# A change to a kernel

A Trainium2 kernel in raw Bass. Each change is traced through the code before it is run; then its result is given, and at the end why.

## The inputs

From the reference program:

~~~python
kernel_name = 'mk_macaron_d1_jaxref_r4_d1dc18'
~~~

The reference program's inputs, by name, type and shape:

~~~text
L0_attn_x: float32 [16, 512, 256]
L0_attn_Wq: float32 [256, 256]
L0_attn_bq: float32 [256]
L0_attn_Wk: float32 [256, 256]
L0_attn_bk: float32 [256]
L0_attn_Wv: float32 [256, 256]
L0_attn_bv: float32 [256]
L0_attn_Wo: float32 [256, 256]
L0_attn_bo: float32 [256]
L0_ffn_sim_matrix: float32 [256, 16]
L0_ffn_gates: float32 [16]
L0_ffn_q_proj: float32 [16, 256, 64]
L0_ffn_k_proj: float32 [16, 256, 64]
L0_ffn_v_proj: float32 [16, 256, 64]
L0_ffn_o_proj: float32 [16, 64, 256]
~~~

## The kernel

This version passes the check below. Parts that the changes do not touch are left out, as marked.

~~~python
from contextlib import ExitStack
import concourse.bass as bass
from concourse import mybir
F32 = mybir.dt.float32
BF16 = mybir.dt.bfloat16
ALU = mybir.AluOpType
ACT = mybir.ActivationFunctionType
ds = bass.ds
P = 128
NB, T, D = 16, 512, 256
KC = D // P
TPB = T // P
TILES = NB * TPB
H, HD = 16, D // 16
HG = 4
GROUPS = H // HG
E, ED = 16, 64
QKV = 3 * ED
TOPK = 31
ROUNDS = (TOPK + 7) // 8
LAST = TOPK - 8 * (ROUNDS - 1) - 1
TH = 8 * (ROUNDS - 1) + LAST
PASSES = 2 * ROUNDS - 1
GANG = 8
LIGHT = (1, 3, 5,)
FOUND = 8 * (ROUNDS - 1)
ORDER = [(p, i, k) for p in range(GANG // 2) for k in range(PASSES) for i in range(2) if k < PASSES - 2 or 2 * p + i not in LIGHT]
STEEP = 2.0 ** 80
LOWER = 2.0 ** 40
STEEPER = 2.0 ** 110
MASKED = -1.0e30
BIG = 3.0e38
CTXW = HG * (HD + 1)
SPAN = 64
UNITS, PAIRS, QUADS = SPAN, SPAN // 2, SPAN // 4
TILE = SPAN // TPB
RING = 16
HALF = RING // 2
RINGX = 7
FIRST, LOOP, FINAL = -2, (2, 13), 17
TURN = 2
SC, EV, TOP, OUTS, GAP, TR, PTE, PV, CT, CTT, CTX = 2, 3, 4, 10, 11, 16, 17, 18, 19, 20, 21
LOW, LCOPY, LTOP, LPICK, LTH = 6, 6, 8, 9, 10
AT = {
    "a": {k: v - 2 * TILE for k, v in {
        "ctx_rec": 69, "ctx_norm": 71, "ctxT": 72, "x": 74, "x_mean": 75, "x_sq": 76, "x_rstd": 77, "h": 78,
        "hT": 79, "h_rinv": 79, "lg": 81, "shift": 82, "top": 83, "pair": 84, "repl": 85, "gate": 87,
        "gate_exp": 88, "gate_em": 89, "gate_sum": 90, "rw": 91, "rwT": 92, "rw_st": 93, "hs": 96, "qkv": 104,
        "qkT": 105, "sc": 107, "sc_max": 107, "sc_nmax": 109, "sc_exp": 110, "sc_rec": 111, "sc_norm": 112,
        "pT": 114, "rb2": 110, "attT": 116, "mix": 117, "y": 119, "out": 120,
    }.items()},
    "b": {k: v - SPAN for k, v in {
        "x_ld": -51, "x_sum": -48, "x_mean": -47, "x_sq": -46, "x_rstd": -45, "h": -44, "hT": -43, "h_rinv": -43,
        "lg": -41, "shift": -40, "top": -39, "pair": -38, "repl": -37, "gate": -34, "gate_exp": -33,
        "gate_em": -32, "gate_sum": -31, "rw": -30, "rwT": -29, "rw_st": -28, "hs": -24, "qkv": -16, "qkT": -15,
        "sc": -14, "sc_max": -13, "sc_nmax": -11, "sc_exp": -10, "sc_rec": -9, "sc_norm": -8, "pT": -6,
        "rb2": -10, "attT": -4, "mix": -3, "y": 0, "y_mean": 2, "y_sq": 3, "y_rstd": 4, "y_norm": 5, "xn": 8,
    }.items()},
}
PROJ = {"Q0": 57 - SPAN, "K0": 59 - SPAN, "V0": 61 - SPAN, "V1": 62 - SPAN, "Q1": 68 - SPAN, "K1": 70 - SPAN}
VMOVE = 7
FILLS = {
    "a": {k: (AT["a"][k], TILE, TILES) for k in ("ctxT", "x", "hT", "lg", "rwT", "qkT", "sc", "pT", "attT", "y")},
    "b": {k: (AT["b"][k], TILE, TILES) for k in ("hT", "lg", "rwT", "qkT", "sc", "pT", "attT", "y", "xn")}
    | {k: (s, SPAN, NB) for k, s in PROJ.items()},
}
CHUNKS = {(n, c): (AT[n]["hs"] + 2 * c, TILE, TILES) for n in "ab" for c in range(4)}
GROUPED = {n: (AT[n]["qkv"], TILE, TILES) for n in "ab"}
MIXES = {n: (AT[n]["mix"], TILE, TILES) for n in "ab"}
class Window:
    def __init__(self, v, lo, hi, turn=1, ahead=0):
        self.v, self.lo, self.hi, self.turn, self.ahead = v, lo, hi, turn, ahead
    def count(self, k, c):
        return self.v * (self.turn * k) + (self.ahead * k + c) if k else c
def due(w, j, slot, period, total):
    if (j - slot) % period:
        return None
    k, c = SPAN // period, (j - slot) // period
    lo, hi = k * w.lo + c, k * w.hi + c
    if hi < 0 or lo >= total:
        return None
    assert 0 <= lo and hi < total
    return w.count(k, c), c
SOON = {"SC": {0: -4, 1: 1, 2: 7, 3: 10}, "EV": {0: -3, 1: 2, 2: 8, 3: 11},
        "TOP": {0: -3, 1: -2, 2: 2, 3: 4, 4: 8, 5: 10, 6: 13, 7: 15}}
def soon(w, j, key, slot, period, total):
    k = SPAN // period
    if w.lo == w.hi:
        for n, at in SOON[key].items():
            if w.lo * SPAN + j == at:
                return n, n - k * w.lo
    at = due(w, j, slot, period, total)
    return None if at and w.lo == w.hi and at[0] in SOON[key] else at
def earlier(w, j, events):
    k_all = c_all = 0
    for slot, period, total in events:
        k, c = SPAN // period, -((slot - j) // period)
        lo, hi = k * w.lo + c, k * w.hi + c
        if hi <= 0:
            continue
        if lo >= total:
            c_all += total
        elif w.lo == w.hi:
            c_all += min(max(lo, 0), total)
        else:
            assert 0 <= lo and hi <= total
            k_all, c_all = k_all + k, c_all + c
    return w.count(k_all, c_all)
def passed(w, c, k):
    p, i = c % GANG // 2, c % 2
    return w.count(SPAN // GANG * len(ORDER), c // GANG * len(ORDER) + ORDER.index((p, i, k)) + 1)
def light(w, j, slot):
    for k, u in enumerate(LIGHT):
        if at := due(w, j, slot + u // 2 * 2, GANG, SPAN // GANG * NB):
            n, c = at
            return n * len(LIGHT) + k, c * len(LIGHT) + k, GANG * c + u
    return None
def fill(n, w, j):
    return earlier(w, j, FILLS[n].values())
def build(nc, x, wqk, bqk, wv, bv, wo, bo, sim, gates, wf, wof, out):
    with ExitStack() as ctx:
        def sb(name, *shape, dtype=F32):
            return ctx.enter_context(nc.sbuf_tensor(name, list(shape), dtype))
        def bank(name):
            return ctx.enter_context(nc.psum_tensor(name, [P, 512], F32))
        def sem(name):
            return ctx.enter_context(nc.semaphore(name))
# ... lines 128 to 150 left out
        QT = sb("QT", P, 2, 2, T)
        KT = sb("KT", P, 2, T)
        V = sb("V", P, TPB, H, 2 * HD)
        Vst = sb("Vst", P, TPB, D)
        S = sb("S", P, RING, T)
        W = sb("W", P, 2, T)
        M8 = sb("M8", P, RING, 8 * ROUNDS)
        OUT = sb("OUT", P, HALF, T, dtype=BF16)
        LM = sb("LM", P, 2, T, dtype=BF16)
        XL = sb("XL", P, 2, T)
# ... lines 161 to 173 left out
        ctxT = sb("ctxT", P, KC, P)
        x1r = sb("x1r", P, RINGX * D)
        RB = sb("RB", P, 2, 4, P)
        HS = sb("HS", P, 2, 4, KC, P)
# ... lines 178 to 180 left out
        xn = sb("xn", P, D)
        smy, mny, vsy, vey, rstdy, nmry = (sb(n, P, 1) for n in ("smy", "mny", "vsy", "vey", "rstdy", "nmry"))
        class Job:
            def __init__(self, n):
                self.n = n
                self.at = AT[n]
                self.x = sb(f"x_{n}", P, TPB, D)
                self.h = sb(f"h_{n}", P, D)
                self.junk = sb(f"junk_{n}", P, D)
                self.hT = sb(f"hT_{n}", P, 2, KC * P)
                self.Lr, self.L, self.R, self.fb, self.fb2, self.pos, self.mk, self.RL, self.eg, self.em, self.rw = (
                    sb(f"{k}_{n}", P, E) for k in ("Lr", "L", "R", "fb", "fb2", "pos", "mk", "RL", "eg", "em", "rw"))
                self.v8 = sb(f"v8_{n}", P, 8)
                self.mr8 = sb(f"mr8_{n}", P, 8)
                (self.sm, self.mn, self.vs, self.ve, self.rstd, self.nmr, self.ss, self.sg, self.rinv, self.na,
                 self.nv, self.gs, self.rgs, self.mxr, self.nm, self.rs, self.rrs) = (
                    sb(f"{k}_{n}", P, 1) for k in ("sm", "mn", "vs", "ve", "rstd", "nmr", "ss", "sg", "rinv", "na",
                                                   "nv", "gs", "rgs", "mxr", "nm", "rs", "rrs"))
                self.rwT = sb(f"rwT_{n}", E, P)
                self.qk = sb(f"qk_{n}", P, 2 * ED)
                self.v = sb(f"v_{n}", P, TPB, 2, ED)
                self.qT = sb(f"qT_{n}", ED, P)
                self.kT = sb(f"kT_{n}", ED, T)
                self.Sr = sb(f"Sr_{n}", P, T)
                self.PTf = sb(f"PTf_{n}", P, T)
                self.attT = sb(f"attT_{n}", P, P)
                self.rows = nc.dram_tensor(f"rows_{n}", (2, E, P), F32, kind="Internal").ap()
                self.F = bank(f"pF{n}")
                self.sem = {k: sem(f"{k}_{n}") for k in (
                    "full", "read", "x_in", "x_sum", "x_mean", "x_sq", "x_eps", "x_rstd", "x_bias", "h_norm", "h_sq",
                    "h_guard", "h_rinv", "shift", "top", "pair", "repl", "gate", "gate_exp", "gate_em", "gate_sum",
                    "gate_rec", "rw", "rw_st", "sc_max", "sc_nmax", "sc_exp", "sc_rec", "sc_norm")}
# ... lines 213 to 221 left out
        LD_ATT = 5 * GROUPS + 4
# ... lines 223 to 234 left out
        s_hs, s_qk, s_qr, s_rb2, s_mix, s_yd = (sem(n) for n in ("s_hs", "s_qk", "s_qr", "s_rb2", "s_mix", "s_yd"))
        block = ctx.enter_context(nc.Block())
        def wait(eng, s, v):
            if not isinstance(v, int) or v > 0:
                eng.wait_ge(s, v)
        def held(eng, s, v):
            wait(eng, s, v)
            eng.sem_inc(s_passed[eng.engine], 1)
        def emit(eng, slot):
            for i in range(FIRST, LOOP[0]):
                for j in range(SPAN):
                    slot(Window(i, i, i), j)
            with eng.Fori(LOOP[0] // TURN, (LOOP[1] + 1) // TURN) as i:
                for a in range(TURN):
                    for j in range(SPAN):
                        slot(Window(i, LOOP[0] + a, LOOP[1] + 1 - TURN + a, TURN, a), j)
            for i in range(LOOP[1] + 1, FINAL + 1):
                for j in range(SPAN):
                    slot(Window(i, i, i), j)
        def tile(J, key, w, j, ahead=0):
            return due(w, j + ahead, J.at[key], TILE, TILES) if key in J.at else None
        def chunk_no(w, j):
            return earlier(w, j, CHUNKS.values())
        def at_proj(key, w, j):
            return due(w, j, PROJ[key], SPAN, NB)
        def at_end(J, key, t):
            if not isinstance(t, int) or key in ("x_rstd", "h_rinv", "y_rstd"):
                return False
            if J.n == "b":
                return t < TPB
            return t >= TILES - (3 if key in ("hs", "sc_nmax", "sc_rec", "mix") else 2)
        def power(eng, ns, src, v1, v2, op1, op2, guarded, out, exponent, guard_ready, out_ready, t):
            ops = (op1,) if op2 is None else (op1, op2)
            ns.tensor_scalar(guarded[:], src[:], v1, v2, *ops).then_inc(guard_ready, 1)
            eng.wait_ge(guard_ready, t + 1)
            ns.tensor_tensor(out[:], guarded[:], exponent[:, 0:1], ALU.pow).then_inc(out_ready, 1)
        def inverse(ends, out, of):
            if ends:
                return nc.vector.reciprocal(out[:], of[:])
            return nc.gpsimd.tensor_tensor(out[:], of[:], minus_one[:, 0:1], ALU.pow)
        def layer(eng, ns, J, w, j, ends):
            q = J.sem
            def mine(key, ahead=0):
                at = tile(J, key, w, j, ahead)
                return at if at and at_end(J, key, at[0]) == ends else None
            if at := mine("ctx_norm"):
                t, c = at
                eng.wait_ge(q["ctx_rec"], t + 1)
                src = ctxr[:, c % 2, :, :].rearrange("p g (h e) -> p g h e", h=HG)
                ns.tensor_tensor(ctxn[:], src[:, :, :, 0:HD],
                                        crec[:].unsqueeze(3).broadcast_to([P, GROUPS, HG, HD]), ALU.mult
                                        ).then_inc(q["ctx_norm"], 1)
            if at := mine("x_mean"):
                t, c = at
                if J.n == "b":
                    held(eng, q["x_sum"], t + 1)
                else:
                    held(eng, q["read"], fill("a", w, j + J.at["x"] - J.at["x_mean"]) + 1)
                ns.tensor_scalar(J.mn[:], J.sm[:], -1.0 / D, None, ALU.mult).then_inc(q["x_mean"], 1)
            if at := mine("x_rstd"):
                t, c = at
                held(eng, q["x_sq"], t + 1)
                power(eng, ns, J.vs, 1.0 / D, 1e-5, ALU.mult, ALU.add, J.ve, J.rstd, minus_half, q["x_eps"], q["x_rstd"], t)
                held(eng, q["x_rstd"], t + 1)
                ns.tensor_scalar(J.nmr[:], J.mn[:], J.rstd[:], None, ALU.mult).then_inc(q["x_bias"], 1)
            if at := mine("h_rinv"):
                t, c = at
                held(eng, q["h_sq"], t + 1)
                power(eng, ns, J.ss, 1e-24, None, ALU.max, None, J.sg, J.rinv, minus_half, q["h_guard"], q["h_rinv"], t)
            if at := mine("shift"):
                t, c = at
                eng.wait_ge(q["read"], fill(J.n, w, j + J.at["lg"] - J.at["shift"]) + 1)
                ns.tensor_tensor(J.L[:], J.Lr[:], sig[:], ALU.subtract).then_inc(q["shift"], 1)
            if at := mine("pair"):
                t, c = at
                held(eng, q["top"], t + 1)
                ns.tensor_copy(J.mr8[:, 0:2], J.v8[:, 0:2]).then_inc(q["pair"], 1)
            if at := mine("gate"):
                t, c = at
                g = q["gate"]
                if ends:
                    wait(eng, g, 7 * t)
                eng.wait_ge(q["repl"], t + 1)
                ns.tensor_tensor(J.fb[:], J.R[:], J.L[:], ALU.subtract).then_inc(g, 1)
                ns.tensor_scalar(J.na[:], J.v8[:, 0:1], 0.0, None, ALU.is_le).then_inc(g, 1)
                ns.tensor_scalar(J.pos[:], J.L[:], 0.0, None, ALU.is_gt).then_inc(g, 1)
                ns.tensor_scalar(J.RL[:], J.L[:], 0.0, None, ALU.max).then_inc(g, 1)
                ns.tensor_scalar(J.nv[:], J.v8[:, 0:1], 0.0, -1.0, ALU.max, ALU.mult).then_inc(g, 1)
                held(eng, g, 7 * t + 5)
# ... lines 324 to 326 left out
            if at := mine("gate_em"):
                t, c = at
                eng.wait_ge(q["gate_exp"], t + 1)
                ns.tensor_tensor(J.em[:], J.eg[:], J.mk[:], ALU.mult).then_inc(q["gate_em"], 1)
            if at := mine("rw"):
                t, c = at
                held(eng, q["gate_sum"], t + 1)
                inverse(ends, J.rgs, J.gs).then_inc(q["gate_rec"], 1)
                held(eng, q["gate_rec"], t + 1)
                ns.tensor_scalar(J.rw[:], J.em[:], J.rgs[:], None, ALU.mult).then_inc(q["rw"], 1)
            for k in range(4):
                if at := mine("hs", -2 * k):
                    t, c = at
                    m = chunk_no(w, j)
                    chunks = [ev for key, ev in CHUNKS.items() if key[1] % 2 == k % 2]
                    eng.wait_ge(s_rb[k % 2], 16 * earlier(w, j, chunks) + 16)
                    wait(eng, s_qk, m - 1)
                    if ends or isinstance(m, int) and m == 4 * TPB:
                        wait(eng, s_hs, m)
                    ns.tensor_tensor(
                        HS[:, k % 2, :, :, :],
                        J.hT[:, c % 2, :].rearrange("p (k t) -> p k t", k=KC).unsqueeze(1).broadcast_to([P, 4, KC, P]),
                        RB[:, k % 2, :, :].unsqueeze(2).broadcast_to([P, 4, KC, P]), ALU.mult).then_inc(s_hs, 1)
            if at := mine("sc_nmax"):
                t, c = at
                held(eng, q["sc_max"], t + 1)
                ns.tensor_scalar(J.nm[:], J.mxr[:], -ED ** -0.5, None, ALU.mult).then_inc(q["sc_nmax"], 1)
            if at := mine("sc_rec"):
                t, c = at
                held(eng, q["sc_exp"], t + 1)
                inverse(ends, J.rrs, J.rs).then_inc(q["sc_rec"], 1)
            if at := mine("mix"):
                t, c = at
                n = earlier(w, j, MIXES.values())
                eng.wait_ge(q["read"], fill(J.n, w, j + J.at["attT"] - J.at["mix"]) + 1)
                eng.wait_ge(s_rb2, 32 * n + 32)
                wait(eng, s_yd, n)
                ns.tensor_tensor(mixT[:], J.attT[:].unsqueeze(1).broadcast_to([P, 8, P]), RB2[:], ALU.mult
                                        ).then_inc(s_mix, 1)
            if at := mine("y_mean"):
                t, c = at
                held(eng, q["read"], fill("b", w, j + J.at["y"] - J.at["y_mean"]) + 1)
                ns.tensor_scalar(mny[:], smy[:], -1.0 / D, None, ALU.mult).then_inc(q["y_mean"], 1)
            if at := mine("y_rstd"):
                t, c = at
                held(eng, q["y_sq"], t + 1)
                power(eng, ns, vsy, 1.0 / D, 1e-5, ALU.mult, ALU.add, vey, rstdy, minus_half, q["y_eps"], q["y_rstd"], t)
                held(eng, q["y_rstd"], t + 1)
                ns.tensor_scalar(nmry[:], mny[:], rstdy[:], None, ALU.mult).then_inc(q["y_bias"], 1)
        x_t = x.rearrange("b (n p) d -> (b n) p d", p=P)
        out_t = out.rearrange("b (n p) d -> (b n) p d", p=P)
        @block.sync
        def _(sp):
# ... lines 380 to 406 left out
            def ffn(J, w, j):
# ... lines 408 to 413 left out
                        sp.dma_start(J.x[:, c % TPB, :], x_t[ds(t, 1)].rearrange("a p d -> (a p) d")).then_inc(q["x_in"], 16)
                if at := tile(J, "rw_st", w, j):
                    t, c = at
                    held(sp, q["read"], fill(J.n, w, j + J.at["rwT"] - J.at["rw_st"]) + 1)
                    if not (isinstance(t, int) and t < 2):
                        held(sp, s_mix, earlier(w, j + J.at["mix"] - J.at["rw_st"] - 2 * TILE, MIXES.values()) + 1)
                    sp.dma_start(J.rows[c % 2], J.rwT[:]).then_inc(q["rw_st"], 16)
                for k in range(4):
                    if at := tile(J, "hs", w, j, 3 - 2 * k):
                        t, c = at
                        held(sp, q["rw_st"], 16 * t + 16)
                        held(sp, s_hs, chunk_no(w, j + 3) - 1)
# ... lines 426 to 430 left out
                if at := tile(J, "rb2", w, j):
                    t, c = at
                    held(sp, q["rw_st"], 16 * t + 16)
                    held(sp, s_mix, earlier(w, j, MIXES.values()))
                    pairs = J.rows[c % 2].rearrange("(c o) t -> o c t", o=2)
                    for o in range(2):
                        sp.dma_start(RB2[o * ED:(o + 1) * ED, :, :], pairs[o].partition_broadcast(ED)
                                     ).then_inc(s_rb2, 16)
                if at := tile(J, "out", w, j):
                    t, c = at
                    held(sp, q["read"], fill("a", w, j + J.at["y"] - J.at["out"]) + 1)
                    sp.dma_start(out_t[ds(t, 1)].rearrange("a p d -> (a p) d"), y[:]).then_inc(q["out_st"], 16)
            def slot(w, j):
                for n in "ab":
                    ffn(jobs[n], w, j)
            emit(sp, slot)
            sp.wait_ge(jobs["a"].sem["out_st"], 16 * TILES)
        @block.tensor
        def _(pe):
# ... lines 450 to 458 left out
            def turn_bias():
                pe.wait_ge(s_ld_wo, 64)
                for c in range(KC):
                    nc.tensor.matmul(pO[0:1, 0:D], bv_col[:, c:c + 1], wo_sb[:, c, :], start=c == 0, stop=False)
                nc.tensor.matmul(pO[0:1, 0:D], ones[0:1, 0:1], bo_row[:, 0, :], start=False, stop=True).then_inc(s_bop, 1)
            def ffn(J, w, j):
                q, F = J.sem, J.F
                n = fill(J.n, w, j)
                if at := tile(J, "ctxT", w, j):
# ... lines 468 to 484 left out
                if at := tile(J, "hT", w, j):
# ... lines 486 to 491 left out
                if at := tile(J, "lg", w, j):
# ... lines 493 to 498 left out
                if at := tile(J, "rwT", w, j):
                    t, c = at
                    wait(pe, q["read"], n)
                    pe.wait_ge(q["rw"], t + 1)
                    nc.tensor.transpose(F[0:E, 0:P], J.rw[:], ident[:]).then_inc(q["full"], 1)
                if at := tile(J, "qkT", w, j):
                    t, c = at
                    wait(pe, q["read"], n)
                    held(pe, s_qr, earlier(w, j, GROUPED.values()))
                    for k in range(2):
                        mm = nc.tensor.transpose(F[0:ED, k * P:(k + 1) * P], J.qk[:, k * ED:(k + 1) * ED], ident[:])
                    mm.then_inc(q["full"], 1)
                if at := tile(J, "sc", w, j):
# ... lines 512 to 517 left out
                if at := tile(J, "pT", w, j):
                    t, c = at
                    wait(pe, q["read"], n)
                    pe.wait_ge(q["sc_norm"], t + 1)
                    for k in range(c % TPB + 1):
                        mm = nc.tensor.transpose(F[:, k * P:(k + 1) * P], J.Sr[:, k * P:(k + 1) * P], ident[:])
                    mm.then_inc(q["full"], 1)
                if at := tile(J, "attT", w, j):
# ... lines 526 to 531 left out
                if at := tile(J, "y", w, j, 1):
                    t, c = at
                    if isinstance(t, int) and (J.n, t) == ("b", 0):
                        pe.wait_ge(s_half, 1)
                    wait(pe, q["read"], fill(J.n, w, j + 1))
                    pe.wait_ge(s_mix, earlier(w, j + 1, MIXES.values()))
                    for k in range(4):
                        nc.tensor.matmul(F[:, 0:D], mixT[:, k, :], wof_sb[:, k, :], start=k == 0, stop=False)
                if at := tile(J, "y", w, j):
# ... lines 541 to 546 left out
                if at := tile(J, "xn", w, j):
# ... lines 548 to 553 left out
            def project(w, j):
                q, F = jobs["b"].sem, jobs["b"].F
                for c in range(2):
                    for i, key in enumerate((f"Q{c}", f"K{c}")):
                        if not at_proj(key, w, j):
                            continue
                        wait(pe, q["read"], fill("b", w, j))
                        for k in range(KC):
                            mm = nc.tensor.matmul(F[:], wqk_sb[:, i * KC + k, c * P:(c + 1) * P], xnT[:, k, :],
                                                  start=k == 0, stop=k == KC - 1)
                        mm.then_inc(q["full"], 1)
                    if at_proj(f"V{c}", w, j):
                        wait(pe, q["read"], fill("b", w, j))
                        for m in range(2):
                            for k in range(KC):
# ... lines 569 to 572 left out
            def scores(n, c):
                m, g = c % QUADS // GROUPS, c % GROUPS
                for h in range(HG):
                    r = 32 * h
                    nc.tensor.matmul(pST[h][:], QT[r:r + 32, g // 2, g % 2, m * P:(m + 1) * P], KT[r:r + 32, g // 2, :],
                                     start=True, stop=True).then_inc(s_sc, 1)
            def group(J, w, j):
                for k in range(4):
                    if at := tile(J, "hs", w, j, -1 - 2 * k):
                        t, c = at
                        if k == 0:
                            wait(pe, s_qr, earlier(w, j, GROUPED.values()))
                        if isinstance(t, int) and (J.n, t) == ("b", 0):
                            pe.wait_ge(s_ld_wf[k], 16)
                        pe.wait_ge(s_hs, chunk_no(w, j))
                        for e in range(4):
                            for i in range(KC):
                                at = (4 * k + e) * QKV
                                mm = nc.tensor.matmul(pQ[:, 0:QKV], HS[:, k % 2, e, i, :], wf_sb[:, i, at:at + QKV],
                                                      start=k + e + i == 0, stop=(k, e, i) == (3, 3, 1))
                        mm.then_inc(s_qk, 1)
            def slot(w, j):
                for n in "ab":
                    ffn(jobs[n], w, j)
                if (w.lo, j) == (-1, 0):
                    turn_bias()
                    pe.wait_ge(s_ld_att, 16 * LD_ATT)
                project(w, j)
                if at := due(w, j, TR, 4, QUADS * NB):
                    n, c = at
                    pe.wait_ge(s_ev, w.count(SPAN, 4 * (c + 4)) if w.lo != w.hi else min(4 * (n + 4), UNITS * NB))
                    for h in range(HG):
                        pe.wait_ge(s_gap, w.count(SPAN, 4 * c + h + 1))
                        r = (4 * c + h) % RING
                        for k in range(TPB):
                            keys = slice(k * P, (k + 1) * P)
                            nc.tensor.matmul(pST[h][:, keys], S[:, r, keys], ident[:], is_transpose=True,
                                             start=True, stop=False)
                            mm = nc.tensor.matmul(pST[h][:, keys], OUT[:, r % HALF, keys], steep[:], start=False, stop=True)
                        mm.then_inc(s_pt, 1)
                if at := due(w, j, CTT, 4, QUADS * NB):
                    n, c = at
                    pe.wait_ge(s_oc, n + 1)
                    nc.tensor.transpose(pO[:, P:2 * P], cT[:], ident[:]).then_inc(s_ot, 1)
                if at := soon(w, j, "SC", SC, 4, QUADS * NB):
                    n, c = at
                    if c % QUADS in (0, 2):
                        key = "K0" if c % QUADS == 0 else "K1"
                        sl = PROJ[key] + (c - c % QUADS) * 4
                        pe.wait_ge(jobs["b"].sem["read"], fill("b", w, sl) + 1)
                    wait(pe, s_ev, w.count(SPAN, 4 * c))
                    wait(pe, s_pe, w.count(SPAN, 4 * (c - 3)))
                    scores(n, c)
                if at := due(w, j, PV, 4, QUADS * NB):
                    n, c = at
                    g = c % GROUPS
                    if c % QUADS < GROUPS:
                        pe.wait_ge(s_vm, w.count(GROUPS, c // QUADS * GROUPS + g + 1))
                    wait(pe, s_o, n)
                    pe.wait_ge(s_pe, w.count(SPAN, 4 * (c + 1)))
                    for k in range(TPB):
                        for h in range(HG):
                            mm = nc.tensor.matmul(pO[32 * h:32 * h + 32, 0:P], V[:, k, HG * g + h, :],
                                                  PTs[:, h, k * P:(k + 1) * P], start=k == 0, stop=k == TPB - 1)
                    mm.then_inc(s_pv, 1)
                for n in "ab":
                    group(jobs[n], w, j)
            emit(pe, slot)
        @block.scalar
        def _(act):
# ... lines 643 to 655 left out
                if at := tile(J, "x_sq", w, j):
# ... lines 657 to 667 left out
                if at := tile(J, "gate_exp", w, j):
# ... lines 669 to 671 left out
                if at := tile(J, "gate_sum", w, j):
# ... lines 673 to 675 left out
                if at := tile(J, "sc_exp", w, j):
# ... lines 677 to 681 left out
                if at := tile(J, "sc_norm", w, j):
# ... lines 683 to 686 left out
                if at := tile(J, "qkv", w, j):
# ... lines 688 to 702 left out
            def leave(J, w, j):
# ... lines 704 to 706 left out
                if tile(J, "ctxT", w, j):
                    act.wait_ge(q["full"], n)
                    nc.scalar.copy(ctxT[:], two).then_inc(q["read"], 1)
                if at := tile(J, "x", w, j):
                    t, c = at
                    act.wait_ge(q["full"], n)
                    nc.scalar.activation(J.x[:, c % TPB, :], F[:, 0:D], ACT.Copy, accum_out=J.sm[:]).then_inc(q["read"], 1)
                if at := tile(J, "hT", w, j):
                    t, c = at
                    if not (isinstance(t, int) and t < 2):
                        act.wait_ge(s_hs, chunk_no(w, j + J.at["hs"] + 6 - J.at["hT"] - 2 * TILE) + 1)
                    act.wait_ge(q["full"], n)
                    nc.scalar.copy(J.hT[:, c % 2, :], F[:, 0:D]).then_inc(q["read"], 1)
                if at := tile(J, "lg", w, j):
                    t, c = at
                    act.wait_ge(q["h_rinv"], t + 1)
                    act.wait_ge(q["full"], n)
                    nc.scalar.activation(J.Lr[:], F[:, 0:E], ACT.Copy, scale=J.rinv[:]).then_inc(q["read"], 1)
                if at := tile(J, "rwT", w, j):
                    t, c = at
                    wait(act, q["rw_st"], 16 * t)
                    act.wait_ge(q["full"], n)
                    nc.scalar.copy(J.rwT[:], F[0:E, 0:P]).then_inc(q["read"], 1)
                if at := tile(J, "qkT", w, j):
                    t, c = at
# ... lines 732 to 735 left out
                if at := tile(J, "sc", w, j):
# ... lines 737 to 740 left out
                if at := tile(J, "pT", w, j):
# ... lines 742 to 744 left out
                    nc.scalar.copy(J.PTf[:, 0:wide], F[:, 0:wide]).then_inc(q["read"], 1)
                if at := tile(J, "attT", w, j):
                    t, c = at
                    wait(act, s_mix, earlier(w, j, MIXES.values()))
                    act.wait_ge(q["full"], n)
                    nc.scalar.copy(J.attT[:], F[:, 0:P]).then_inc(q["read"], 1)
                if at := tile(J, "y", w, j):
                    t, c = at
# ... lines 753 to 760 left out
                if at := tile(J, "xn", w, j):
# ... lines 762 to 779 left out
                        nc.scalar.copy(Vst[:, 2 * c:2 * c + 2, :], F[:].rearrange("p (n m) -> p n m", n=2)
                                       ).then_inc(q["read"], 1)
            def slot(w, j):
                if (w.lo, j) == divmod(AT["b"]["hs"], SPAN):
                    act.wait_ge(s_ld_wof, 16)
                    nc.scalar.mul(wof_sb[:], wof_sb[:], 0.5).then_inc(s_half, 1)
                if (w.lo, j) == (-1, 0):
# ... lines 787 to 795 left out
                if at := soon(w, j, "EV", EV, 4, QUADS * NB):
                    n, c = at
                    wait(act, s_pt, w.count(SPAN, 4 * (c - 3)))
                    for h in range(HG):
                        act.wait_ge(s_sc, w.count(SPAN, 4 * c + h + 1))
                        nc.scalar.copy(S[:, (4 * c + h) % RING, :], pST[h][:]).then_inc(s_ev, 1)
                if at := due(w, j, PTE, 4, QUADS * NB):
# ... lines 803 to 857 left out
        def _(dve):
# ... lines 859 to 880 left out
            nc.vector.memset(V[:, :, :, HD:HD + 1], 1.0).then_inc(s_ini, 1)
            dve.wait_ge(s_ini, 3)
            def ffn(J, w, j):
                q = J.sem
                if at := tile(J, "ctx_rec", w, j):
                    t, c = at
                    held(dve, s_o, GROUPS * t + GROUPS)
                    nc.vector.reciprocal(crec[:], ctxr[:, c % 2, :, :].rearrange("p g (h e) -> p g h e", h=HG)[:, :, :, HD]
                                         ).then_inc(q["ctx_rec"], 1)
                if at := tile(J, "top", w, j):
                    t, c = at
                    held(dve, q["shift"], t + 1)
                    nc.vector.max(J.v8[:], J.L[:]).then_inc(q["top"], 1)
                if at := tile(J, "repl", w, j):
                    t, c = at
                    held(dve, q["pair"], t + 1)
                    nc.vector.match_replace(J.R[:], J.mr8[:], J.L[:], -BIG).then_inc(q["repl"], 1)
                if at := tile(J, "sc_max", w, j):
                    t, c = at
                    held(dve, q["read"], fill(J.n, w, j + J.at["sc"] - J.at["sc_max"]) + 1)
                    nc.vector.reduce_max(J.mxr[:], J.Sr[:, 0:(c % TPB + 1) * P], axis=mybir.AxisListType.X
                                         ).then_inc(q["sc_max"], 1)
            def last_round(w, j):
                if at := light(w, j, LTOP):
                    n, c, u = at
                    held(dve, s_lx, n + 1)
                    nc.vector.max(M8[:, u % RING, FOUND:FOUND + 8], XL[:, c % 2, :]).then_inc(s_ltop, 1)
            def slot(w, j):
                if (w.lo, j) == (-1, 0):
                    dve.wait_ge(s_ld_att, 16 * LD_ATT)
                    nc.vector.tensor_tensor(kbias[:], bias[:, :, 0, 1], bias[:, :, 1, 1], ALU.add).then_inc(s_kb, 1)
                if at := soon(w, j, "TOP", TOP, 2, PAIRS * NB):
                    n, c = at
                    src = [S[:, (2 * c + i) % RING, :] for i in range(2)]
                    for p, i, k in ORDER:
                        u = 2 * c + i
                        if p != c % (GANG // 2):
                            continue
                        m = M8[:, u % RING, k // 2 * 8:k // 2 * 8 + 8]
                        if k == 0:
                            held(dve, s_ev, w.count(SPAN, u + 1))
                        else:
                            held(dve, s_tk, passed(w, u, k - 1))
                        if k % 2 == 0:
                            nc.vector.max(m, src[i]).then_inc(s_tk, 1)
                        else:
                            nc.vector.match_replace(W[:, i, :], m, src[i], -BIG).then_inc(s_tk, 1)
                            src[i] = W[:, i, :]
                        if (i, k) == (1, 1):
                            last_round(w, j)
                if soon(w, j, "TOP", TOP, 2, PAIRS * NB) is None:
                    last_round(w, j)
                for n in "ab":
                    ffn(jobs[n], w, j)
                    layer(dve, nc.vector, jobs[n], w, j, True)
# ... lines 936 to 956 left out
            def ffn(J, w, j):
                layer(pool, nc.gpsimd, J, w, j, False)
            def slot(w, j):
                if at := light(w, j, LCOPY):
                    n, c, u = at
                    r = u % RING
                    wait(pool, s_ltop, n - 1)
                    pool.wait_ge(s_low, n + 1)
                    nc.gpsimd.tensor_tensor(XL[:, c % 2, :], S[:, r, :], LM[:, c % 2, :], ALU.subtract).then_inc(s_lx, 1)
                if at := light(w, j, LPICK):
                    n, c, u = at
                    r = u % RING
                    held(pool, s_low, n + 1)
                    nc.gpsimd.tensor_scalar(pos[:], cnt[:, c % 2, :], -1.0 / LOWER, -float(TH + 1), ALU.mult, ALU.max).then_inc(s_lpos, 1)
                    wait(pool, s_lval, n)
                    held(pool, s_lpos, n + 1)
                    nc.gpsimd.tensor_scalar(pick[:], iota[:], pos[:], None, ALU.is_equal).then_inc(s_lpick, 1)
                    pool.wait_ge(s_lpick, n + 1)
                    wait(pool, s_lth, n - 1)
                    pool.wait_ge(s_ltop, n + 1)
                    nc.gpsimd.tensor_tensor(picked[:, c % 2, :], pick[:], M8[:, r, FOUND - 1:FOUND + 7], ALU.mult
                                            ).then_inc(s_lval, 1)
                for n in "ab":
                    ffn(jobs[n], w, j)
            emit(pool, slot)
def kernel(**inputs):
# ... lines 983 to 986 left out
    def heads(w):
        w = w.reshape(GROUPS, HG, HD, -1)
        w = np.concatenate([w, np.zeros_like(w)], axis=2)
        return w.reshape(GROUPS, P, -1)
    def by_chunk(w):
        return w.reshape(-1, P, w.shape[-1]).transpose(1, 0, 2)
# ... lines 993 to 1009 left out
    args = [nc.dram_tensor(f"in_{k}", a.shape, mybir.dt.from_np(a.dtype), kind="ExternalInput").ap()
            for k, a in arrays.items()]
    out = nc.dram_tensor("out_y", (NB, T, D), F32, kind="ExternalOutput").ap()
# ... lines 1013 to 1016 left out
~~~

## The check

Each version is built for the chip and then run in the instruction-level simulator with its race detector on. The run must end, and the outputs must be finite and agree with the reference within bounds. A version can fail by a data race, a semaphore race, a deadlock, NaN or inf, wrong values, a read of memory that it has not written, or a refusal by the build. The simulator fills memory that was never written with NaN and refuses most reads of bytes that still belong to an earlier tile.

## Change 1, to the kernel above

~~~diff
--- before.py
+++ after.py
@@ -45,28 +45,64 @@
     "a": {k: v - 2 * TILE for k, v in {
         "ctx_rec": 69, "ctx_norm": 71, "ctxT": 72, "x": 74, "x_mean": 75, "x_sq": 76, "x_rstd": 77, "h": 78,
         "hT": 79, "h_rinv": 79, "lg": 81, "shift": 82, "top": 83, "pair": 84, "repl": 85, "gate": 87,
-        "gate_exp": 88, "gate_em": 89, "gate_sum": 90, "rw": 91, "rwT": 92, "rw_st": 93, "hs": 96, "qkv": 104,
+        "gate_exp": 88, "gate_em": 89, "gate_sum": 90, "rw": 91, "rwT": 92, "rw_st": 93, "hs0": 96, "hs1": 98, "hs2": 100, "hs3": 102, "qkv": 104,
         "qkT": 105, "sc": 107, "sc_max": 107, "sc_nmax": 109, "sc_exp": 110, "sc_rec": 111, "sc_norm": 112,
         "pT": 114, "rb2": 110, "attT": 116, "mix": 117, "y": 119, "out": 120,
     }.items()},
     "b": {k: v - SPAN for k, v in {
         "x_ld": -51, "x_sum": -48, "x_mean": -47, "x_sq": -46, "x_rstd": -45, "h": -44, "hT": -43, "h_rinv": -43,
         "lg": -41, "shift": -40, "top": -39, "pair": -38, "repl": -37, "gate": -34, "gate_exp": -33,
-        "gate_em": -32, "gate_sum": -31, "rw": -30, "rwT": -29, "rw_st": -28, "hs": -24, "qkv": -16, "qkT": -15,
+        "gate_em": -32, "gate_sum": -31, "rw": -30, "rwT": -29, "rw_st": -28, "hs0": -24, "hs1": -22, "hs2": -20, "hs3": -18, "qkv": -16, "qkT": -15,
         "sc": -14, "sc_max": -13, "sc_nmax": -11, "sc_exp": -10, "sc_rec": -9, "sc_norm": -8, "pT": -6,
         "rb2": -10, "attT": -4, "mix": -3, "y": 0, "y_mean": 2, "y_sq": 3, "y_rstd": 4, "y_norm": 5, "xn": 8,
     }.items()},
 }
+LASTS = {
+    59: {k: v + 3 * TILE - SPAN for k, v in AT["a"].items()} | {
+        "sc_max": 60, "sc_nmax": 60, "sc_exp": 60, "sc_rec": 60, "sc_norm": 61, "pT": 61, "rb2": 58, "attT": 62,
+        "mix": 63, "y": 67, "out": 68},
+    60: {
+        "ctx_rec": 36, "ctx_norm": 36, "ctxT": 37, "x": 40, "x_mean": 40, "x_sq": 41, "x_rstd": 41, "h": 42,
+        "hT": 42, "h_rinv": 42, "lg": 45, "shift": 45, "top": 47, "pair": 47, "repl": 48, "gate": 48,
+        "gate_exp": 49, "gate_em": 49, "gate_sum": 50, "rw": 50, "rwT": 51, "rw_st": 51, "hs0": 56, "hs1": 58,
+        "hs2": 60, "hs3": 62, "qkv": 64, "qkT": 64, "sc": 68, "sc_max": 68, "sc_nmax": 68, "sc_exp": 69,
+        "sc_rec": 69, "sc_norm": 70, "pT": 70, "rb2": 68, "attT": 71, "mix": 72, "y": 75, "out": 76},
+    61: {
+        "ctx_rec": 52, "ctx_norm": 52, "ctxT": 53, "x": 56, "x_mean": 56, "x_sq": 57, "x_rstd": 57, "h": 58,
+        "hT": 58, "h_rinv": 58, "lg": 60, "shift": 60, "top": 61, "pair": 61, "repl": 62, "gate": 62,
+        "gate_exp": 63, "gate_em": 63, "gate_sum": 64, "rw": 64, "rwT": 65, "rw_st": 66, "hs0": 69, "hs1": 74,
+        "hs2": 79, "hs3": 84, "qkv": 86, "qkT": 87, "sc": 88, "sc_max": 88, "sc_nmax": 88, "sc_exp": 90,
+        "sc_rec": 90, "sc_norm": 91, "pT": 92, "rb2": 88, "attT": 93, "mix": 94, "y": 96, "out": 97},
+    62: {
+        "ctx_rec": 66, "ctx_norm": 66, "ctxT": 69, "x": 72, "x_mean": 72, "x_sq": 73, "x_rstd": 73, "h": 74,
+        "hT": 76, "h_rinv": 75, "lg": 77, "shift": 77, "top": 78, "pair": 78, "repl": 79, "gate": 79,
+        "gate_exp": 80, "gate_em": 80, "gate_sum": 81, "rw": 81, "rwT": 81, "rw_st": 82, "hs0": 88, "hs1": 90,
+        "hs2": 92, "hs3": 94, "qkv": 96, "qkT": 97, "sc": 98, "sc_max": 98, "sc_nmax": 98, "sc_exp": 99,
+        "sc_rec": 99, "sc_norm": 100, "pT": 100, "rb2": 98, "attT": 101, "mix": 102, "y": 104, "out": 105},
+    63: {
+        "ctx_rec": 82, "ctx_norm": 82, "ctxT": 82, "x": 83, "x_mean": 83, "x_sq": 84, "x_rstd": 84, "h": 85,
+        "hT": 85, "h_rinv": 85, "lg": 86, "shift": 86, "top": 87, "pair": 87, "repl": 88, "gate": 88,
+        "gate_exp": 89, "gate_em": 89, "gate_sum": 90, "rw": 90, "rwT": 91, "rw_st": 91, "hs0": 97, "hs1": 99,
+        "hs2": 101, "hs3": 103, "qkv": 105, "qkT": 105, "sc": 106, "sc_max": 106, "sc_nmax": 106, "sc_exp": 107,
+        "sc_rec": 107, "sc_norm": 108, "pT": 108, "rb2": 106, "attT": 109, "mix": 110, "y": 112, "out": 113},
+}
+def slot_of(n, key, t):
+    if n == "a" and t in LASTS:
+        return (NB - 1) * SPAN + LASTS[t][key]
+    return AT[n][key] + t * TILE
+def events(n, key):
+    last = [t for t in LASTS if n == "a"]
+    return [(AT[n][key], TILE, TILES - len(last))] + [(slot_of(n, key, t), SPAN, 1) for t in last]
 PROJ = {"Q0": 57 - SPAN, "K0": 59 - SPAN, "V0": 61 - SPAN, "V1": 62 - SPAN, "Q1": 68 - SPAN, "K1": 70 - SPAN}
 VMOVE = 7
 FILLS = {
-    "a": {k: (AT["a"][k], TILE, TILES) for k in ("ctxT", "x", "hT", "lg", "rwT", "qkT", "sc", "pT", "attT", "y")},
-    "b": {k: (AT["b"][k], TILE, TILES) for k in ("hT", "lg", "rwT", "qkT", "sc", "pT", "attT", "y", "xn")}
-    | {k: (s, SPAN, NB) for k, s in PROJ.items()},
+    "a": [ev for k in ("ctxT", "x", "hT", "lg", "rwT", "qkT", "sc", "pT", "attT", "y") for ev in events("a", k)],
+    "b": [ev for k in ("hT", "lg", "rwT", "qkT", "sc", "pT", "attT", "y", "xn") for ev in events("b", k)]
+    + [(s, SPAN, NB) for s in PROJ.values()],
 }
-CHUNKS = {(n, c): (AT[n]["hs"] + 2 * c, TILE, TILES) for n in "ab" for c in range(4)}
-GROUPED = {n: (AT[n]["qkv"], TILE, TILES) for n in "ab"}
-MIXES = {n: (AT[n]["mix"], TILE, TILES) for n in "ab"}
+CHUNKS = [[ev for n in "ab" for ev in events(n, f"hs{k}")] for k in range(4)]
+GROUPED = [ev for n in "ab" for ev in events(n, "qkv")]
+MIXES = [ev for n in "ab" for ev in events(n, "mix")]
 class Window:
     def __init__(self, v, lo, hi, turn=1, ahead=0):
         self.v, self.lo, self.hi, self.turn, self.ahead = v, lo, hi, turn, ahead
@@ -116,7 +152,7 @@
             return n * len(LIGHT) + k, c * len(LIGHT) + k, GANG * c + u
     return None
 def fill(n, w, j):
-    return earlier(w, j, FILLS[n].values())
+    return earlier(w, j, FILLS[n])
 def build(nc, x, wqk, bqk, wv, bv, wo, bo, sim, gates, wf, wof, out):
     with ExitStack() as ctx:
         def sb(name, *shape, dtype=F32):
@@ -252,9 +288,18 @@
                 for j in range(SPAN):
                     slot(Window(i, i, i), j)
         def tile(J, key, w, j, ahead=0):
-            return due(w, j + ahead, J.at[key], TILE, TILES) if key in J.at else None
+            if w.lo == w.hi and J.n == "a" and key in J.at:
+                for t in LASTS:
+                    if SPAN * w.lo + j + ahead == slot_of("a", key, t):
+                        return t, t - TPB * w.lo
+            at = due(w, j + ahead, J.at[key], TILE, TILES) if key in J.at else None
+            return None if at and w.lo == w.hi and J.n == "a" and at[0] in LASTS else at
+        def apart(J, t, key, other, back=0):
+            if isinstance(t, int):
+                return slot_of(J.n, other, t - back) - slot_of(J.n, key, t)
+            return J.at[other] - J.at[key] - back * TILE
         def chunk_no(w, j):
-            return earlier(w, j, CHUNKS.values())
+            return earlier(w, j, sum(CHUNKS, []))
         def at_proj(key, w, j):
             return due(w, j, PROJ[key], SPAN, NB)
         def at_end(J, key, t):
@@ -262,7 +307,7 @@
                 return False
             if J.n == "b":
                 return t < TPB
-            return t >= TILES - (3 if key in ("hs", "sc_nmax", "sc_rec", "mix") else 2)
+            return t >= TILES - (3 if key[:2] == "hs" or key in ("sc_nmax", "sc_rec", "mix") else 2)
         def power(eng, ns, src, v1, v2, op1, op2, guarded, out, exponent, guard_ready, out_ready, t):
             ops = (op1,) if op2 is None else (op1, op2)
             ns.tensor_scalar(guarded[:], src[:], v1, v2, *ops).then_inc(guard_ready, 1)
@@ -289,7 +334,7 @@
                 if J.n == "b":
                     held(eng, q["x_sum"], t + 1)
                 else:
-                    held(eng, q["read"], fill("a", w, j + J.at["x"] - J.at["x_mean"]) + 1)
+                    held(eng, q["read"], fill("a", w, j + apart(J, t, "x_mean", "x")) + 1)
                 ns.tensor_scalar(J.mn[:], J.sm[:], -1.0 / D, None, ALU.mult).then_inc(q["x_mean"], 1)
             if at := mine("x_rstd"):
                 t, c = at
@@ -303,7 +348,7 @@
                 power(eng, ns, J.ss, 1e-24, None, ALU.max, None, J.sg, J.rinv, minus_half, q["h_guard"], q["h_rinv"], t)
             if at := mine("shift"):
                 t, c = at
-                eng.wait_ge(q["read"], fill(J.n, w, j + J.at["lg"] - J.at["shift"]) + 1)
+                eng.wait_ge(q["read"], fill(J.n, w, j + apart(J, t, "shift", "lg")) + 1)
                 ns.tensor_tensor(J.L[:], J.Lr[:], sig[:], ALU.subtract).then_inc(q["shift"], 1)
             if at := mine("pair"):
                 t, c = at
@@ -335,10 +380,10 @@
                 held(eng, q["gate_rec"], t + 1)
                 ns.tensor_scalar(J.rw[:], J.em[:], J.rgs[:], None, ALU.mult).then_inc(q["rw"], 1)
             for k in range(4):
-                if at := mine("hs", -2 * k):
+                if at := mine(f"hs{k}"):
                     t, c = at
                     m = chunk_no(w, j)
-                    chunks = [ev for key, ev in CHUNKS.items() if key[1] % 2 == k % 2]
+                    chunks = CHUNKS[k % 2] + CHUNKS[k % 2 + 2]
                     eng.wait_ge(s_rb[k % 2], 16 * earlier(w, j, chunks) + 16)
                     wait(eng, s_qk, m - 1)
                     if ends or isinstance(m, int) and m == 4 * TPB:
@@ -357,8 +402,8 @@
                 inverse(ends, J.rrs, J.rs).then_inc(q["sc_rec"], 1)
             if at := mine("mix"):
                 t, c = at
-                n = earlier(w, j, MIXES.values())
-                eng.wait_ge(q["read"], fill(J.n, w, j + J.at["attT"] - J.at["mix"]) + 1)
+                n = earlier(w, j, MIXES)
+                eng.wait_ge(q["read"], fill(J.n, w, j + apart(J, t, "mix", "attT")) + 1)
                 eng.wait_ge(s_rb2, 32 * n + 32)
                 wait(eng, s_yd, n)
                 ns.tensor_tensor(mixT[:], J.attT[:].unsqueeze(1).broadcast_to([P, 8, P]), RB2[:], ALU.mult
@@ -414,12 +459,12 @@
                         sp.dma_start(J.x[:, c % TPB, :], x_t[ds(t, 1)].rearrange("a p d -> (a p) d")).then_inc(q["x_in"], 16)
                 if at := tile(J, "rw_st", w, j):
                     t, c = at
-                    held(sp, q["read"], fill(J.n, w, j + J.at["rwT"] - J.at["rw_st"]) + 1)
+                    held(sp, q["read"], fill(J.n, w, j + apart(J, t, "rw_st", "rwT")) + 1)
                     if not (isinstance(t, int) and t < 2):
-                        held(sp, s_mix, earlier(w, j + J.at["mix"] - J.at["rw_st"] - 2 * TILE, MIXES.values()) + 1)
+                        held(sp, s_mix, earlier(w, j + apart(J, t, "rw_st", "mix", 2), MIXES) + 1)
                     sp.dma_start(J.rows[c % 2], J.rwT[:]).then_inc(q["rw_st"], 16)
                 for k in range(4):
-                    if at := tile(J, "hs", w, j, 3 - 2 * k):
+                    if at := tile(J, f"hs{k}", w, j, 3):
                         t, c = at
                         held(sp, q["rw_st"], 16 * t + 16)
                         held(sp, s_hs, chunk_no(w, j + 3) - 1)
@@ -431,14 +476,14 @@
                 if at := tile(J, "rb2", w, j):
                     t, c = at
                     held(sp, q["rw_st"], 16 * t + 16)
-                    held(sp, s_mix, earlier(w, j, MIXES.values()))
+                    held(sp, s_mix, earlier(w, j, MIXES))
                     pairs = J.rows[c % 2].rearrange("(c o) t -> o c t", o=2)
                     for o in range(2):
                         sp.dma_start(RB2[o * ED:(o + 1) * ED, :, :], pairs[o].partition_broadcast(ED)
                                      ).then_inc(s_rb2, 16)
                 if at := tile(J, "out", w, j):
                     t, c = at
-                    held(sp, q["read"], fill("a", w, j + J.at["y"] - J.at["out"]) + 1)
+                    held(sp, q["read"], fill("a", w, j + apart(J, t, "out", "y")) + 1)
                     sp.dma_start(out_t[ds(t, 1)].rearrange("a p d -> (a p) d"), y[:]).then_inc(q["out_st"], 16)
             def slot(w, j):
                 for n in "ab":
@@ -504,7 +549,7 @@
                 if at := tile(J, "qkT", w, j):
                     t, c = at
                     wait(pe, q["read"], n)
-                    held(pe, s_qr, earlier(w, j, GROUPED.values()))
+                    held(pe, s_qr, earlier(w, j, GROUPED))
                     for k in range(2):
                         mm = nc.tensor.transpose(F[0:ED, k * P:(k + 1) * P], J.qk[:, k * ED:(k + 1) * ED], ident[:])
                     mm.then_inc(q["full"], 1)
@@ -534,7 +579,7 @@
                     if isinstance(t, int) and (J.n, t) == ("b", 0):
                         pe.wait_ge(s_half, 1)
                     wait(pe, q["read"], fill(J.n, w, j + 1))
-                    pe.wait_ge(s_mix, earlier(w, j + 1, MIXES.values()))
+                    pe.wait_ge(s_mix, earlier(w, j + 1, MIXES))
                     for k in range(4):
                         nc.tensor.matmul(F[:, 0:D], mixT[:, k, :], wof_sb[:, k, :], start=k == 0, stop=False)
                 if at := tile(J, "y", w, j):
@@ -578,10 +623,10 @@
                                      start=True, stop=True).then_inc(s_sc, 1)
             def group(J, w, j):
                 for k in range(4):
-                    if at := tile(J, "hs", w, j, -1 - 2 * k):
+                    if at := tile(J, f"hs{k}", w, j, -1):
                         t, c = at
                         if k == 0:
-                            wait(pe, s_qr, earlier(w, j, GROUPED.values()))
+                            wait(pe, s_qr, earlier(w, j, GROUPED))
                         if isinstance(t, int) and (J.n, t) == ("b", 0):
                             pe.wait_ge(s_ld_wf[k], 16)
                         pe.wait_ge(s_hs, chunk_no(w, j))
@@ -714,7 +759,7 @@
                 if at := tile(J, "hT", w, j):
                     t, c = at
                     if not (isinstance(t, int) and t < 2):
-                        act.wait_ge(s_hs, chunk_no(w, j + J.at["hs"] + 6 - J.at["hT"] - 2 * TILE) + 1)
+                        act.wait_ge(s_hs, chunk_no(w, j + apart(J, t, "hT", "hs3", 2)) + 1)
                     act.wait_ge(q["full"], n)
                     nc.scalar.copy(J.hT[:, c % 2, :], F[:, 0:D]).then_inc(q["read"], 1)
                 if at := tile(J, "lg", w, j):
@@ -745,7 +790,7 @@
                     nc.scalar.copy(J.PTf[:, 0:wide], F[:, 0:wide]).then_inc(q["read"], 1)
                 if at := tile(J, "attT", w, j):
                     t, c = at
-                    wait(act, s_mix, earlier(w, j, MIXES.values()))
+                    wait(act, s_mix, earlier(w, j, MIXES))
                     act.wait_ge(q["full"], n)
                     nc.scalar.copy(J.attT[:], F[:, 0:P]).then_inc(q["read"], 1)
                 if at := tile(J, "y", w, j):
@@ -780,7 +825,7 @@
                         nc.scalar.copy(Vst[:, 2 * c:2 * c + 2, :], F[:].rearrange("p (n m) -> p n m", n=2)
                                        ).then_inc(q["read"], 1)
             def slot(w, j):
-                if (w.lo, j) == divmod(AT["b"]["hs"], SPAN):
+                if (w.lo, j) == divmod(AT["b"]["hs0"], SPAN):
                     act.wait_ge(s_ld_wof, 16)
                     nc.scalar.mul(wof_sb[:], wof_sb[:], 0.5).then_inc(s_half, 1)
                 if (w.lo, j) == (-1, 0):
@@ -897,7 +942,7 @@
                     nc.vector.match_replace(J.R[:], J.mr8[:], J.L[:], -BIG).then_inc(q["repl"], 1)
                 if at := tile(J, "sc_max", w, j):
                     t, c = at
-                    held(dve, q["read"], fill(J.n, w, j + J.at["sc"] - J.at["sc_max"]) + 1)
+                    held(dve, q["read"], fill(J.n, w, j + apart(J, t, "sc_max", "sc")) + 1)
                     nc.vector.reduce_max(J.mxr[:], J.Sr[:, 0:(c % TPB + 1) * P], axis=mybir.AxisListType.X
                                          ).then_inc(q["sc_max"], 1)
             def last_round(w, j):
~~~

### Trace

1. The diff, in order.
   - `AT`: key `hs` becomes `hs0` to `hs3`, 2 slots apart, for both jobs.
   - `LASTS`, `slot_of`, `events`: separate slots for tiles 59 to 63 of job a, counted from (NB-1)*SPAN = 960.
   - `FILLS`, `CHUNKS`, `GROUPED`, `MIXES`: now lists of events (feeding counts for `read`, `s_hs`, `s_qr`, `s_mix`).
   - `tile`: matches the new slots. `apart`: slot distance between two keys. `chunk_no` and `at_end` are adapted.
   - `x_mean`, `shift`, `hs`, `mix`, `rw_st`, `rb2`, `out`, `qkT`, `y`, group, `hT`, `attT`, `sc_max`: thresholds go through the new helpers. The `divmod` uses `hs0`. No buffer, bank or shape changes.

2. Do the new event lists survive the hardware loop, windows 2 to 13? A regular list of job a now has total 59. For slot 37 and j=63, c = -((37-63)//16) = 2 and hi = 52+2 = 54, below 59. A single event at 981 gives c = -(918//64) = -14 and hi = 13-14 = -1, which `if hi <= 0: continue` skips. The asserts hold.

3. Does `tile` return the right pair? Tile 60 gives t=60, c = 60-4*w.lo. `due` gives c = t-4*w.lo as well, so the parity for `c % 2` and `c % TPB` is kept. The generic match for 59 to 63 is suppressed by `at[0] in LASTS`. LASTS[59] is AT+48-64+960 = AT+944 = AT+59*16, the old place, apart from its late overrides. The last slot is 960+113 = 1073, under 18*64 = 1152. This closes.

4. `earlier` counts strictly before a slot, so two fills of bank `pFa` in one slot would break the counts. Relative to 960:
   - 58: 8, 10, 15, 17, 28, 41, 43, 50, 52, 55
   - 59: 24, 26, 31, 33, 44, 57, 59, 61, 62, 67
   - 60: 37, 40, 42, 45, 51, 64, 68, 70, 71, 75
   - 61: 53, 56, 58, 60, 65, 87, 88, 92, 93, 96
   - 62: 69, 72, 76, 77, 81, 97, 98, 100, 101, 104
   - 63: 82, 83, 85, 86, 91, 105, 106, 108, 109, 112

   Tiles 55 to 57 leave 1, 2, 4, 7, 9, 11, 12, 18, 20, 23, 25, 27, 34, 36, 39. No value repeats. The `y` preludes sit at 54, 66, 74, 95, 103, 111, none of them a fill slot. The bank is used one fill at a time.

5. Chunks: 58 at 32..38, 59 at 48..54, 60 at 56..62, 61 at 69, 74, 79, 84, 62 at 88..94, 63 at 97..103. They are distinct and grouped per tile. The `hT` guard uses `hs3` of t-2: 60 at 42 against 38, 61 at 58 against 54, 62 at 76 against 62, 63 at 85 against 84. All lie in the past, so this closes.

6. Ties between a producer and a consumer come next. Most consumers wait by tile (`t + 1`), or by `apart(...)` plus 1, which names the producer itself. `x_mean`, `shift`, `sc_max` tied with their fills are therefore safe. The `qkT` hunk is different:
   `held(pe, s_qr, earlier(w, j, GROUPED))`
   It has no +1 and no `apart`. In the old tables `qkv` is 104 and `qkT` is 105, so the own event at j-1 was counted.

7. Is `qkv` always before `qkT` in the new tables? 59: 56 and 57. 61: 86 and 87. 62: 96 and 97. For 60 both are 64, and for 63 both are 105.
   - Tile 60: absolute slot 1024, window 16, j=0. The event (1024, 64, 1) gives c = -(1024//64) = -16 and lo = hi = 0, so `if hi <= 0: continue` drops it.
   - The threshold is 64 (job b) + 60 (tiles 0 to 59 of a) = 124. Tile 60's own increment would be the 125th.

8. Does something else order the transpose after the write of `J.qk`? The other wait is `wait(pe, q["read"], n)`, with n the fills before slot 64. The last of these is `attT` of 59 at slot 62, whose ScalarE read precedes the `qkv` slot in stream order. It proves nothing about `qkv` at 64. Just before, in slot 63, TensorE issues the last chunk (`hs3` at 62, ahead -1) with `mm.then_inc(s_qk, 1)`.
   - The body of ScalarE's `qkv` branch is left out. It can only evacuate `pQ` once the chunks are accumulated. The `s_qr` count is confirmed by the group's use of it before `pQ` is overwritten.
   - TensorE therefore reads `J.qk[:, k * ED:(k + 1) * ED]` under count 124, which was already met when its group for tile 60 began: `wait(pe, s_qr, ...)` at slot 57 asked for the same 124. ScalarE's write of tile 60 into the same SBUF bytes is ordered with that read by nothing. The Trainium skill's overview says that engines synchronize only through semaphores and that unsynced access to the same memory is a real hazard. This is a data race on `qk_a`.

9. The remaining producer order: `rw_st` waits for `mix` of t-2.
   - 60: slot 51 against mix 58 at 53. `rb2` of 58 went out at 46, and the RB load for hs2 of 59 at 49, so the mix can arrive.
   - 61: 66 against 63. 62: 82 against 72. Both closed.
   - 63: slot 91 against mix 61 at 94. The threshold is 64+61+1 = 126, exactly mix 61. In the sync `ffn`, `rw_st` stands before the `hs` loop, and in slot 91 that loop holds the load for `hs3` of 62 (94-3).

10. Who runs mix 61? `at_end` gives t >= 61 to VectorE for `mix` and for hs. In slot 94 `layer` issues `hs3` of 62 before `mix` of 61, and `hs3` waits on `s_rb[1]`, fed by the load held behind `rw_st`. The load lines themselves are left out, but the `s_rb` wait implies them. SP waits for mix 61, mix 61 waits behind hs3 of 62, and hs3 waits for SP. That is a cycle, at slots 91 to 94.

11. `rb2` against mix: 58 against 53, 68 against 63, 88 against 72, 98 against 94, 106 against 102. These all close, as do the `y` preludes, each after its mix.

12. Weighing: two faults stand. The missing own count at `qkT` of tile 60 occurs at slot 64 and holds on every schedule, since the threshold was satisfied long before. The cycle begins only at slot 91, later in all streams concerned, and tile 60's `qkv` can run before it. The race detector should meet the unordered `qk_a` accesses first. The forecast is a data race, with deadlock as the second candidate.

Verdict before the run: it fails with a data race (chance of passing: 3 in 100).

### Result

The version deadlocked.

~~~text
DeadlockException: Deadlock detected!
simulate(): machine quiescent with 8 timeline(s) still parked — deadlock:
  Core 0: ACT waits for PL, PL waits for ACT.
  The program has branches, so an instruction said to be still to come may never run.
  Core 0: ACT is stuck at I-22507 (Activation, kernel.py:725): sc_nmax_a (Sem125) is 59 and must be >= 60. PL I-38938 (TensorScalarPtr, kernel.py:398) would add 1, but comes 4 instructions after I-38932, where PL is stuck; 4 more instructions would add to it.
  Core 0: PL is stuck at I-38932 (TensorTensor, kernel.py:352): read_a (Sem101) is 605 and must be >= 606. ACT I-22510 (Activation, kernel.py:769) would add 1, but comes 2 instructions after I-22507, where ACT is stuck; 34 more instructions would add to it.
  Core 0: PE is stuck at I-12695 (EventSemaphore, just before kernel.py:568): read_a (Sem101) is 605 and must be >= 606. ACT I-22510 (Activation, kernel.py:769) would add 1, but comes 2 instructions after I-22507, where ACT is stuck; 34 more instructions would add to it.
  Core 0: SP is stuck at I-2064 (EventSemaphore, just before kernel.py:465): read_a (Sem101) is 605 and must be >= 610. ACT I-22510 (Activation, kernel.py:769) would add 1, but comes 2 instructions after I-22507, where ACT is stuck; 34 more instructions would add to it.
  Core 0: DVE is stuck at I-32938 (EventSemaphore, just before kernel.py:938): shift_a (Sem113) is 61 and must be >= 62. PL I-38932 (TensorTensor, kernel.py:352) would add 1, but PL is stuck at it;
~~~

## Trying a fix

The message stops ACT at tile 59's `sc_exp`, which needs `sc_nmax_a` 60, and PL at tile 61's `shift`, which needs `read_a` 606. `LASTS` puts both, and tile 61's `lg`, in slot 60. PL's `layer` issues `shift` before tile 59's `sc_nmax`. ACT issues `sc_exp` before `lg`'s copy, the 606th read. This closes a cycle; PE, SP and DVE only follow it. Tile 61's `shift` must leave that slot; 61 keeps it before `pair` on PL. The tables carry two more ordering faults, which steps 8 and 10 found: `qkT` of 60 and 63 ties with `qkv` and waits one `s_qr` short, so it must name its own `qkv`; `rw_st` of 63 at 91 blocks the load for `hs3` of 62, so it belongs at 94.

~~~diff
--- before.py
+++ after.py
@@ -70,5 +70,5 @@
     61: {
         "ctx_rec": 52, "ctx_norm": 52, "ctxT": 53, "x": 56, "x_mean": 56, "x_sq": 57, "x_rstd": 57, "h": 58,
-        "hT": 58, "h_rinv": 58, "lg": 60, "shift": 60, "top": 61, "pair": 61, "repl": 62, "gate": 62,
+        "hT": 58, "h_rinv": 58, "lg": 60, "shift": 61, "top": 61, "pair": 61, "repl": 62, "gate": 62,
         "gate_exp": 63, "gate_em": 63, "gate_sum": 64, "rw": 64, "rwT": 65, "rw_st": 66, "hs0": 69, "hs1": 74,
         "hs2": 79, "hs3": 84, "qkv": 86, "qkT": 87, "sc": 88, "sc_max": 88, "sc_nmax": 88, "sc_exp": 90,
@@ -83,5 +83,5 @@
         "ctx_rec": 82, "ctx_norm": 82, "ctxT": 82, "x": 83, "x_mean": 83, "x_sq": 84, "x_rstd": 84, "h": 85,
         "hT": 85, "h_rinv": 85, "lg": 86, "shift": 86, "top": 87, "pair": 87, "repl": 88, "gate": 88,
-        "gate_exp": 89, "gate_em": 89, "gate_sum": 90, "rw": 90, "rwT": 91, "rw_st": 91, "hs0": 97, "hs1": 99,
+        "gate_exp": 89, "gate_em": 89, "gate_sum": 90, "rw": 90, "rwT": 91, "rw_st": 94, "hs0": 97, "hs1": 99,
         "hs2": 101, "hs3": 103, "qkv": 105, "qkT": 105, "sc": 106, "sc_max": 106, "sc_nmax": 106, "sc_exp": 107,
         "sc_rec": 107, "sc_norm": 108, "pT": 108, "rb2": 106, "attT": 109, "mix": 110, "y": 112, "out": 113},
@@ -550,5 +550,5 @@
                     t, c = at
                     wait(pe, q["read"], n)
-                    held(pe, s_qr, earlier(w, j, GROUPED))
+                    held(pe, s_qr, earlier(w, j + apart(J, t, "qkT", "qkv"), GROUPED) + 1)
                     for k in range(2):
                         mm = nc.tensor.transpose(F[0:ED, k * P:(k + 1) * P], J.qk[:, k * ED:(k + 1) * ED], ident[:])
~~~

In slot 60 the Pool engine now reaches `sc_nmax` without needing `lg`, and in slot 61 `shift`, `top`, `pair` follow in that order. The `qkT` threshold for tile 60 becomes 125; regular tiles keep theirs. `rw_st` of 63 now follows the load for `hs3` of 62 and still precedes its own `hs0` load in slot 94. Remaining risk lies in left-out ScalarE lines and in tight buffer reuse that the deadlock hid; a pass is more likely than not. Chance of passing: 77 in 100.

The patched version passed the check.

The run confirms that the three edits together pass the check; the patched version was not run on a chip. No run tested a hunk alone, so the `qkT` and `rw_st` hunks are not proven. The `shift` hunk removes the printed cycle. Tile 61's `shift` gives up one slot and tile 63's `rw_st` three. Issuing `sc_nmax` before `shift` in `layer` would also break the slot 60 cycle.

## Why change 1 failed

The rule comes from the code and the message: a stream blocked at a wait never reaches a later increment. The PSUM page of the Trainium skill calls the ScalarE, VectorE and GpSimd queues strict FIFO, so a chip would hang too (not run).

Before the change every tile kept the same distances: `lg` 81, `shift` 82, `sc_nmax` 109, `sc_exp` 110. With a period of 16 slots, no other tile's `lg` or `shift` fell into the slot of an `sc_nmax` or `sc_exp` that it could block.

The trace in hindsight. Step 6 went wrong: "`x_mean`, `shift`, `sc_max` tied with their fills are therefore safe." It tested only that each wait named its producer. It did not ask what stood before that producer on ScalarE and behind the wait on Pool. Step 3 set aside tile 59's "late overrides". Later steps used its moved fills and `rb2`, but none looked at its `sc_nmax` or `sc_exp`. Listing slot 60 in the code order of both Pool's `layer` and ScalarE would have shown them beside `lg` and `shift` of 61.

Step 12 ranked slots 64 and 91 first, though slot 60 precedes both.

The unordered `qk_a` access at tile 60 follows from the printed counts, and the cycle of slots 91 to 94 from the `s_rb` and `s_mix` waits. Both also rest on left-out lines: ScalarE's `qkv` branch and the loads that feed `s_rb`. Neither was seen in a run, since the deadlock came first. The patched version changes the lines behind both.

To carry over. When tiles get hand-made slots in per-engine streams, list their work in each engine's issue order, within a shared slot and across slots, and look for a wait placed ahead of an increment that the awaited engine needs first.
